# Rebalancing of the two-block MoE kernel: per-layernorm split of normalise work, first gate product on VectorE, reordered early transposes and score copy, and a new PSUM placement for the last half's down projection

A Trainium2 kernel in raw Bass, reviewed for correctness before it was run.

## The reference

~~~python
import numpy as np
import jax
import jax.numpy as jnp
def _softmax(x, axis=-1):
    return jax.nn.softmax(x, axis=axis)
def _gelu(x):
    return jax.nn.gelu(x, approximate=True)
def _silu(x):
    return jax.nn.silu(x)
def _sigmoid(x):
    return jax.nn.sigmoid(x)
def _layernorm(x, axis=-1, eps=1e-05):
    m = jnp.mean(x, axis=axis, keepdims=True)
    v = jnp.var(x, axis=axis, keepdims=True)
    return (x - m) / jnp.sqrt(v + eps)
def _scatter_add(tgt, idx, src, axis=0):
    return tgt.at[idx].add(src)
def _segment_sum(src, seg, n):
    return jax.ops.segment_sum(src, seg, n)
kernel_name = 'mk_xattn_ffn_d1_seqx_r8_4048bf'
def setup_inputs(seed: int=0):
    np.random.seed(seed)
    _w = jnp.asarray
    def _rec_inputs():
        import jax
        import jax.numpy as jnp
        _rk = jax.random.key(seed)
        x = -0.000125 + 0.9999 * jax.random.normal(jax.random.fold_in(_rk, 1), (4, 256, 256), jnp.float32)
        _lenS = 256 - jax.random.randint(jax.random.fold_in(_rk, 7), (4,), 0, max(1, 256 // 4) + 1, jnp.int32)
        _lenS2 = 256 - jax.random.randint(jax.random.fold_in(_rk, 8), (4,), 0, max(1, 256 // 4) + 1, jnp.int32)
        itok_BxS_13_99985 = jax.random.randint(jax.random.fold_in(_rk, 11), (4, 256), 13, 99986, jnp.int32)
        _ctx_2048P = jax.random.normal(jax.random.fold_in(_rk, 12), (4, 16, 256), jnp.float32)
        _ctx_2048c = jax.random.dirichlet(jax.random.fold_in(_rk, 512), 0.3 * jnp.ones((16,), jnp.float32), (4, 256))
        _ctx_2048t = jnp.einsum('bsk,bkd->bsd', _ctx_2048c, _ctx_2048P)
        _ctx_2048t = _ctx_2048t * jax.lax.rsqrt(jnp.mean(jnp.square(_ctx_2048t)) + 1e-12) * 0.953939
        ctx_2048 = 6.82029e-06 + 0.0200006 * (_ctx_2048t + 0.3 * jax.random.normal(jax.random.fold_in(_rk, 612), (4, 256, 256), jnp.float32))
        return (x, itok_BxS_13_99985, ctx_2048)
    x, itok_BxS_13_99985, ctx_2048 = _rec_inputs()
    def _L0_xattn_setup():
        import jax, jax.numpy as jnp
        import numpy as np
        B, S, D = (4, 512, 256)
        E = 4
        F = 1024 // E
        VOCAB = 12500
        key = jax.random.key(seed)
        k1, k2, k3, k4, k5 = jax.random.split(key, 5)
        hidden_states = jax.random.normal(k1, (B, S, D), dtype=jnp.float32)
        token_ids = jax.random.randint(k2, (B, S), 0, VOCAB, dtype=jnp.int64)
        Wg = jax.random.normal(k3, (E, F, D), dtype=jnp.float32) * 0.02
        Wu = jax.random.normal(k4, (E, F, D), dtype=jnp.float32) * 0.02
        Wd = jax.random.normal(k5, (E, D, F), dtype=jnp.float32) * 0.02
        return {'hidden_states': hidden_states, 'token_ids': token_ids, 'Wg': Wg, 'Wu': Wu, 'Wd': Wd}
    _L0_xattn_all = _L0_xattn_setup()
    _L0_xattn_in = {k: v for k, v in _L0_xattn_all.items() if k in ()}
    del _L0_xattn_all
    def _L0_ffn_setup():
        import jax, jax.numpy as jnp
        import numpy as np
        TOP_K = 2
        key = jax.random.key(seed)
        ks = jax.random.split(key, 5)
        B, T, D, E, H = (4, 256, 256, 8, 176)
        s = 1.0 / np.sqrt(D)
        sh = 1.0 / np.sqrt(H)
        return {'x': jax.random.normal(ks[0], (B, T, D), dtype=jnp.float32), 'Wg': jax.random.normal(ks[1], (E, D), dtype=jnp.float32) * s, 'W1': jax.random.normal(ks[2], (E, H, D), dtype=jnp.float32) * s, 'W2': jax.random.normal(ks[3], (E, H, D), dtype=jnp.float32) * s, 'W3': jax.random.normal(ks[4], (E, D, H), dtype=jnp.float32) * sh}
    _L0_ffn_all = _L0_ffn_setup()
    _L0_ffn_in = {k: v for k, v in _L0_ffn_all.items() if k in ('Wg', 'W1', 'W2', 'W3')}
    del _L0_ffn_all
    return {'x': x, 'itok_BxS_13_99985': itok_BxS_13_99985, 'ctx_2048': ctx_2048, 'L0_ffn_Wg': _L0_ffn_in['Wg'], 'L0_ffn_W1': _L0_ffn_in['W1'], 'L0_ffn_W2': _L0_ffn_in['W2'], 'L0_ffn_W3': _L0_ffn_in['W3']}
def reference(x, itok_BxS_13_99985, ctx_2048, L0_ffn_Wg, L0_ffn_W1, L0_ffn_W2, L0_ffn_W3):
    import jax
    import jax.numpy as jnp
    def _L0_xattn_ref(hidden_states, token_ids, Wg, Wu, Wd):
        import jax, jax.numpy as jnp
        import numpy as np
        B, S, D = (4, 512, 256)
        E = 4
        F = 1024 // E
        VOCAB = 12500
        tokens_per_expert = VOCAB // E
        tid = jnp.clip(token_ids, 0, VOCAB - 1)
        expert_ids = jnp.minimum(tid // tokens_per_expert, E - 1)
        out = jnp.zeros_like(hidden_states)
        for e in range(E):
            g = jax.nn.silu(jnp.einsum('bsd,fd->bsf', hidden_states, Wg[e]))
            u = jnp.einsum('bsd,fd->bsf', hidden_states, Wu[e])
            y = jnp.einsum('bsf,df->bsd', g * u, Wd[e])
            out = jnp.where((expert_ids == e)[..., None], y, out)
        return out
    def _L0_ffn_ref(x, Wg, W1, W2, W3):
        import jax, jax.numpy as jnp
        import numpy as np
        TOP_K = 2
        E = Wg.shape[0]
        scores = jnp.einsum('btd,ed->bte', x, Wg)
        topk_s, topk_i = jax.lax.top_k(scores, TOP_K)
        probs = jax.nn.softmax(topk_s, axis=-1)
        onehot = (topk_i[..., None] == jnp.arange(E)).astype(x.dtype)
        w = jnp.einsum('btk,btke->bte', probs, onehot)
        y = jnp.zeros_like(x)
        for e in range(E):
            h = jax.nn.silu(jnp.einsum('btd,hd->bth', x, W1[e])) * jnp.einsum('btd,hd->bth', x, W2[e])
            y = y + w[..., e:e + 1] * jnp.einsum('bth,dh->btd', h, W3[e])
        return y
    x = x + _L0_xattn_ref(_layernorm(x, axis=-1), itok_BxS_13_99985, ctx_2048, ctx_2048, ctx_2048)
    x = x + _L0_ffn_ref(_layernorm(x, axis=-1), L0_ffn_Wg, L0_ffn_W1, L0_ffn_W2, L0_ffn_W3)
    return x
_drawn_inputs = setup_inputs
def setup_inputs(seed=0):
    import zlib
    import numpy as np
    out = dict(_drawn_inputs(seed))
    spreads = {}
    factors = {}
    for name, (base, spread) in spreads.items():
        noise = np.random.default_rng([zlib.crc32(name.encode()), seed]).standard_normal(out[name].shape)
        drawn = base * np.exp(spread * noise) if base else spread * noise
        out[name] = jnp.asarray(drawn.astype(out[name].dtype))
    for name, factor in factors.items():
        out[name] = (out[name] * factor).astype(out[name].dtype)
    return out
~~~

## The kernel before

This version passed the check below.

~~~python
from contextlib import ExitStack
import concourse.bass as bass
from concourse import mybir
from concourse.alu_op_type import AluOpType as ALU
F32 = mybir.dt.float32
F32R = mybir.dt.float32r
I32 = mybir.dt.int32
U32 = mybir.dt.uint32
ACT = mybir.ActivationFunctionType
P = 128
TOKENS, D = 1024, 256
TILES = TOKENS // P
HALF_TILES = TILES // 2
HALF = HALF_TILES * P
KD = D // P
VOCAB, EXPERTS1, FF1 = 12500, 4, 256
EXPERTS2, FF2 = 8, 176
CHUNKS = (EXPERTS1 * FF1 // P, EXPERTS2 * FF2 // P)
ROWS = (P // EXPERTS1, P // EXPERTS2)
UP_COLS = (KD * P, 2 * KD * P)
PIECE = tuple(n + D for n in UP_COLS)
EPS = 1e-5
PER_EXPERT = VOCAB // EXPERTS1
LAG = 3
BUFFERS = 3
DVE_TILES = 2
RING = 5
WARM = 24
STEPS = [(b, h, c) for b in range(2) for h in range(2) for c in range(CHUNKS[b])]
FIRST = {(b, h): STEPS.index((b, h, 0)) for b in range(2) for h in range(2)}
LAST = {(b, h): FIRST[b, h] + CHUNKS[b] - 1 for b in range(2) for h in range(2)}
NSTEPS = len(STEPS)
WAYS = ((0, 1), (1, 0), (1, 1))
WAY_START = {(0, 1): 0, (1, 0): LAST[0, 0] + 1, (1, 1): LAST[0, 1] + 1}
STAGES = {
    "sum": (None, 1, 2),
    "statistics": (None, 2, 3),
    "inverse_deviation": (2, 3, 4),
    "normalise": (4, 3, 4),
    "transpose_tokens": ((7, 0), (6, 0), (6, 1)),
    "tokens_hi": (7, 5, 6),
    "tokens_lo": (6, 4, 6),
    "scores": (None, (7, 0), (7, 1)),
    "score_rows": (None, 7, 7),
    "transpose_scores": (None, (7, 1), (8, 0)),
    "best_two": (None, 7, 8),
    "tanh": (None, 7, 8),
    "softmax": (None, 7, 8),
    "transpose_gates": ((3, 0), (8, 1), (10, 1)),
    "gates_out": (2, 8, 9),
}
FIRST_PIECES = 4
SPLIT_AT = {1: ((0, 4), (0, 5)), 2: ((0, 6),), 3: ((0, 7),)}
SPLIT_AT |= {q: ((1, c),) for c, q in enumerate((6, 8, 10, 14))}
SPLIT_AT |= {FIRST[1, 0] + c - 4: ((1, c),) for c in range(4, CHUNKS[1])}
VECTOR_LO = ((0, 0), (0, 5), (0, 6), (0, 7))
LATE_LO = (1, 3)
ROUTER_STEP = 10
def due(stage, q, slot=None):
    found = []
    for way, at in zip(WAYS, STAGES[stage]):
        if at is not None and at == ((q - WAY_START[way]) if slot is None else (q - WAY_START[way], slot)):
            found.append(way)
    return found
C_IDENT, C_IOTA = 0, P
CONSTS = P + EXPERTS2
def ffn_moe(nc, x, token_ids, weights1, weights2, router, consts, out):
    x_v = x.rearrange("(p t) d -> p t d", t=TILES)
    out_v = out.rearrange("(p t) d -> p t d", t=TILES)
    ctx = ExitStack()
    with ctx:
        def sb(name, shape, dt=F32):
            return ctx.enter_context(nc.sbuf_tensor(name, shape, dt))
        def sem(name):
            return ctx.enter_context(nc.semaphore(name))
        x_sb = sb("x_sb", [P, TILES, D])
        x2_sb = sb("x2_sb", [P, TILES, D])
        norm = sb("norm", [P, HALF_TILES, D])
        out_sb = x_sb
        ids_sb = sb("ids_sb", [P, TILES], I32)
        consts_sb = sb("consts_sb", [P, CONSTS])
        router_raw = sb("router_raw", [P, KD, EXPERTS2])
        router_hl = sb("router_hl", [P, KD, 2, EXPERTS2], F32R)
        raw = sb("raw", [P, RING, PIECE[1]])
        warm_sb = sb("warm_sb", [P, HALF], mybir.dt.bfloat16)
        w_hi = (sb("w_hi1", [P, CHUNKS[0], PIECE[0]], F32R), sb("w_hi2", [P, CHUNKS[1], PIECE[1]], F32R))
        w_lo = (sb("w_lo1", [P, CHUNKS[0], PIECE[0]], F32R), sb("w_lo2", [P, CHUNKS[1], PIECE[1]], F32R))
        hT_hi = sb("hT_hi", [P, 2, KD, HALF], F32R)
        hT_lo = sb("hT_lo", [P, 2, KD, HALF], F32R)
        gate = sb("gate", [P, 2, HALF])
        gate_rows = sb("gate_rows", [P, TILES, P])
        silu = sb("silu", [P, BUFFERS, HALF])
        gated = sb("gated", [P, BUFFERS, HALF])
        act = sb("act", [P, BUFFERS, HALF])
        act_hi = sb("act_hi", [P, BUFFERS, HALF], F32R)
        act_lo = sb("act_lo", [P, BUFFERS, HALF], F32R)
        reached = sb("reached", [P, EXPERTS1 + 1, TILES])
        one_hot = sb("one_hot", [P, EXPERTS1, TILES])
        stats = sb("stats", [P, TILES, 6])
        mv = sb("mv", [P, TILES, 2])
        var = sb("var", [P, TILES])
        rstd = sb("rstd", [P, TILES])
        shift = sb("shift", [P, TILES])
        minus_mean = sb("minus_mean", [P, TILES])
        minus_half = sb("minus_half", [P, TILES])
        score_part = sb("score_part", [P, HALF_TILES, EXPERTS2])
        score = sb("score", [P, HALF_TILES, EXPERTS2])
        top = sb("top", [P, HALF_TILES, 8])
        top_i = sb("top_i", [P, HALF_TILES, 8], U32)
        score_rows = sb("score_rows", [2 * EXPERTS2, HALF])
        gap = sb("gap", [P, HALF_TILES])
        th = sb("th", [P, HALF_TILES])
        prob = sb("prob", [P, 2, HALF_TILES])
        pick = sb("pick", [P, 2, HALF_TILES, EXPERTS2])
        w_tok = sb("w_tok", [P, HALF_TILES, EXPERTS2])
        z = [ctx.enter_context(nc.psum_tensor(f"z{i}", [P, HALF], F32)) for i in range(4)]
        y = [[ctx.enter_context(nc.psum_tensor(f"y{h}{i}", [P, 2 * D], F32)) for i in range(2)] for h in range(2)]
        x_in = [sem(f"x_in{i}") for i in range(TILES // 2)]
        ids_in, consts_in, router_in = sem("ids_in"), sem("consts_in"), sem("router_in")
        w_in = [[sem(f"w_in{b}_{c}") for c in range(CHUNKS[b])] for b in range(2)]
        w_hi_done, w_lo_pool, w_lo_vector = sem("w_hi_done"), sem("w_lo_pool"), sem("w_lo_vector")
        router_hi_done, router_lo_done = sem("router_hi_done"), sem("router_lo_done")
        reached_done, one_hot_done, gate_rows_done = sem("reached_done"), sem("one_hot_done"), sem("gate_rows_done")
        gate_T, gate_done = sem("gate_T"), sem("gate_done")
        var_done, rstd_done = sem("var_done"), sem("rstd_done")
        norm_done, norm_T = sem("norm_done"), sem("norm_T")
        shift_done, norm_act = sem("shift_done"), sem("norm_act")
        hT_hi_done, hT_lo_done = sem("hT_hi_done"), sem("hT_lo_done")
        scored, score_rows_done, scores_T = sem("scored"), sem("score_rows_done"), sem("scores_T")
        gap_done, th_done = sem("gap_done"), sem("th_done")
        up_done, silu_done, gated_done, act_done = sem("up_done"), sem("silu_done"), sem("gated_done"), sem("act_done")
        act_hi_done, act_lo_done = sem("act_hi_done"), sem("act_lo_done")
        down_done, last_tiles, tile_ready = sem("down_done"), sem("last_tiles"), sem("tile_ready")
        warm_in, x2_done, out_ready, stored = sem("warm_in"), sem("x2_done"), sem("out_ready"), sem("stored")
        vector_chain = sem("vector_chain")
        block = ctx.enter_context(nc.Block())
        ident = consts_sb[:, C_IDENT:C_IDENT + P]
        iota = consts_sb[:, C_IOTA:C_IOTA + EXPERTS2]
        def piece_no(b, c):
            return b * CHUNKS[0] + c + 1
        def wait_lo(engine, b, c):
            vector = [p for p in VECTOR_LO if p <= (b, c)]
            if (b, c) in VECTOR_LO:
                engine.wait_ge(w_lo_vector, len(vector))
            else:
                engine.wait_ge(w_lo_pool, piece_no(b, c) - len(vector))
        def raw_piece(b, c):
            return raw[:, (piece_no(b, c) - 1) % RING, 0:PIECE[b]]
        def ln_no(b, h):
            return 2 * b + h
        LN_PARTS = ((0, range(0, 2)), (0, range(2, 4)), (1, range(4, 8)), (2, range(0, 4)), (3, range(4, 8)))
        def ln_part_no(n, t):
            return [i for i, (m, tiles) in enumerate(LN_PARTS) if m == n and t in tiles][0] + 1
        def gate_bank(b, h):
            return y[1][h] if b == 0 else y[h][0]
        def z_banks(q):
            return [z[q % 4]] if STEPS[q][0] == 0 else z[2 * (q % 2):2 * (q % 2) + 2]
        def act_place(q):
            return z_banks(q)[0][:] if STEPS[q][0] == 0 else act[:, q % BUFFERS, :]
        def tiles_of(h):
            return range(h * HALF_TILES, (h + 1) * HALF_TILES)
        @block.sync
        def _(sp):
            def load_piece(b, c):
                if piece_no(b, c) > RING:
                    n = piece_no(b, c) - RING - 1
                    wait_lo(sp, *((0, n) if n < CHUNKS[0] else (1, n - CHUNKS[0])))
                sp.dma_start(raw_piece(b, c), (weights1, weights2)[b][:, c, :]).then_inc(w_in[b][c], 16)
            def load_x(i):
                sp.dma_start(x_sb[:, 2 * i:2 * i + 2, :], x_v[:, 2 * i:2 * i + 2, :]).then_inc(x_in[i], 16)
            load_x(0)
            load_x(1)
            sp.dma_start(consts_sb[:], consts).then_inc(consts_in, 16)
            for c in range(3):
                load_piece(0, c)
            load_x(2)
            load_x(3)
            for c in range(3, CHUNKS[0]):
                load_piece(0, c)
            sp.dma_start(router_raw[:], router).then_inc(router_in, 16)
            for c in range(CHUNKS[1]):
                load_piece(1, c)
            for pair in range(TILES // 4):
                sp.wait_ge(out_ready, pair + 1)
                tiles = slice(2 * pair, 2 * pair + 2)
                sp.dma_start(out_v[:, tiles, :], out_sb[:, tiles, :]).then_inc(stored, 16)
            for i in (0, 2):
                t = HALF_TILES + i
                sp.wait_ge(tile_ready, i + 1)
                sp.dma_start(out_v[:, t, :], out_sb[:, t, :]).then_inc(stored, 16)
            sp.wait_ge(stored, 16 * (TILES // 4 + HALF_TILES))
        @block.gpsimd
        def _(pool):
            def weight_lo(b, c):
                pool.wait_ge(w_hi_done, piece_no(b, c))
                nc.gpsimd.tensor_tensor(w_lo[b][:, c, :], raw_piece(b, c), w_hi[b][:, c, :].bitcast(F32),
                                        ALU.subtract).then_inc(w_lo_pool, 1)
            def inverse_deviation(b, h):
                for part, (n, tiles) in enumerate(LN_PARTS):
                    if n == ln_no(b, h):
                        pool.wait_ge(var_done, part + 1)
                        cols = slice(tiles.start, tiles.stop)
                        nc.gpsimd.tensor_tensor(rstd[:, cols], var[:, cols], minus_half[:, cols], ALU.pow)\
                            .then_inc(rstd_done, 1)
            def scaled_mean(b, h):
                pool.wait_ge(rstd_done, ln_part_no(ln_no(b, h), h * HALF_TILES))
                cols = slice(h * HALF_TILES + DVE_TILES, (h + 1) * HALF_TILES)
                nc.gpsimd.tensor_tensor(shift[:, cols], minus_mean[:, cols], rstd[:, cols], ALU.mult).then_inc(shift_done, 1)
            nc.gpsimd.memset(minus_half[:], -0.5).then_inc(reached_done, 1)
            nc.gpsimd.memset(reached[:, 0, :], 1.0).then_inc(reached_done, 1)
            nc.gpsimd.memset(reached[:, EXPERTS1, :], 0.0).then_inc(reached_done, 1)
            pool.wait_ge(ids_in, 16)
            for e in range(1, EXPERTS1):
                nc.gpsimd.tensor_scalar(reached[:, e, :], ids_sb[:], float(e * PER_EXPERT), None, ALU.is_ge)\
                    .then_inc(reached_done, 1)
            pool.wait_ge(reached_done, EXPERTS1 + 2)
            nc.gpsimd.tensor_tensor(one_hot[:], reached[:, 0:EXPERTS1, :], reached[:, 1:, :], ALU.subtract)\
                .then_inc(one_hot_done, 1)
            inverse_deviation(0, 0)
            pool.wait_ge(w_lo_vector, 1)
            for c in range(FIRST_PIECES):
                if (0, c) not in VECTOR_LO:
                    weight_lo(0, c)
            for q, (b, h, c) in enumerate(STEPS):
                if b == 0:
                    pool.wait_ge(silu_done, q + 1)
                    if q >= BUFFERS:
                        pool.wait_ge(act_done, q - BUFFERS + 1)
                    if c == 0:
                        pool.wait_ge(gate_done, ln_no(b, h) + 1)
                    nc.gpsimd.tensor_tensor(gated[:, q % BUFFERS, :], silu[:, q % BUFFERS, :], gate[:, h, :], ALU.mult)\
                        .then_inc(gated_done, 1)
                for bb, hh in due("inverse_deviation", q):
                    inverse_deviation(bb, hh)
                    scaled_mean(bb, hh)
                if LATE_LO in SPLIT_AT.get(q - 1, ()):
                    weight_lo(*LATE_LO)
                for piece in SPLIT_AT.get(q, ()):
                    if piece not in VECTOR_LO and piece != LATE_LO:
                        weight_lo(*piece)
        @block.scalar
        def _(act_e):
            def weight_hi(b, c):
                act_e.wait_ge(w_in[b][c], 16)
                nc.scalar.copy(w_hi[b][:, c, :], raw_piece(b, c)).then_inc(w_hi_done, 1)
            def tokens_hi(b, h):
                for k in range(KD):
                    act_e.wait_ge(norm_T, KD * ln_no(b, h) + k + 1)
                    if b == 1 and k == 0:
                        act_e.wait_ge(up_done, LAST[0, h] + 1)
                    nc.scalar.copy(hT_hi[:, h, k, :], y[h][k][:]).then_inc(hT_hi_done, 1)
            def normalise_rest(b, h, src):
                act_e.wait_ge(shift_done, ln_no(b, h))
                act_e.wait_ge(rstd_done, ln_part_no(ln_no(b, h), h * HALF_TILES))
                act_e.wait_ge(norm_T, KD * ln_no(b, h))
                for i in range(DVE_TILES, HALF_TILES):
                    t = h * HALF_TILES + i
                    nc.scalar.activation(norm[:, i, :], src[:, t, :], ACT.Identity, bias=shift[:, t:t + 1],
                                         scale=rstd[:, t:t + 1]).then_inc(norm_act, 1)
            def gates_out(b, h):
                act_e.wait_ge(gate_T, ln_no(b, h) + 1)
                if b == 1:
                    act_e.wait_ge(gated_done, LAST[0, h] + 1)
                nc.scalar.copy(gate[:, h, :], gate_bank(b, h)[:]).then_inc(gate_done, 1)
            def round_act(q):
                act_e.wait_ge(act_done, q + 1)
                if q >= BUFFERS:
                    act_e.wait_ge(down_done, q - BUFFERS + 1)
                nc.scalar.copy(act_hi[:, q % BUFFERS, :], act_place(q)).then_inc(act_hi_done, 1)
            def spread_gates(h):
                t0 = h * HALF_TILES
                rows = gate_rows[:, t0:t0 + HALF_TILES, :].rearrange("p t (e r) -> p t e r", r=ROWS[0])
                picks = one_hot[:, :, t0:t0 + HALF_TILES].rearrange("p e t -> p t e").unsqueeze(3)
                nc.scalar.copy(rows, picks.to_broadcast([P, HALF_TILES, EXPERTS1, ROWS[0]]))\
                    .then_inc(gate_rows_done, 1)
            act_e.dma_start(ids_sb[:], token_ids).then_inc(ids_in, 16)
            nc.scalar.preload_act_table(ACT.Silu)
            weight_hi(0, 0)
            act_e.wait_ge(one_hot_done, 1)
            spread_gates(0)
            weight_hi(0, 1)
            weight_hi(0, 2)
            tokens_hi(0, 0)
            weight_hi(0, 3)
            gates_out(0, 0)
            spread_gates(1)
            for q, (b, h, c) in enumerate(STEPS):
                act_e.wait_ge(up_done, q + 1)
                if q >= BUFFERS:
                    act_e.wait_ge(act_done, q - BUFFERS + 1)
                nc.scalar.activation(silu[:, q % BUFFERS, :], z_banks(q)[0][:], ACT.Silu).then_inc(silu_done, 1)
                first_tokens = [way for way in due("tokens_hi", q) if way != (1, 1)]
                for way in first_tokens:
                    tokens_hi(*way)
                if q >= 1:
                    round_act(q - 1)
                if q == ROUTER_STEP:
                    act_e.wait_ge(router_in, 16)
                    nc.scalar.copy(router_hl[:, :, 0, :], router_raw[:]).then_inc(router_hi_done, 1)
                if not first_tokens:
                    for way in due("tokens_hi", q):
                        tokens_hi(*way)
                for _, hh in due("score_rows", q):
                    act_e.wait_ge(scored, hh + 1)
                    nc.scalar.copy(score_rows[:], y[hh][0][0:2 * EXPERTS2, :]).then_inc(score_rows_done, 1)
                for _, hh in due("tanh", q):
                    act_e.wait_ge(gap_done, hh + 1)
                    nc.scalar.activation(th[:], gap[:], ACT.Tanh, scale=0.5).then_inc(th_done, 1)
                for way in due("gates_out", q):
                    gates_out(*way)
                for piece in SPLIT_AT.get(q, ()):
                    weight_hi(*piece)
                for bb, hh in due("normalise", q):
                    normalise_rest(bb, hh, (x_sb, x2_sb)[bb])
            round_act(NSTEPS - 1)
            for i in (1, 3):
                t = HALF_TILES + i
                act_e.wait_ge(tile_ready, i + 1)
                act_e.dma_start(out_v[:, t, :], out_sb[:, t, :]).then_inc(stored, 16)
        @block.vector
        def _(dve):
            chain = [0]
            def link(ins):
                chain[0] += 1
                ins.then_inc(vector_chain, 1)
                dve.wait_ge(vector_chain, chain[0])
            def statistics(b, h, src):
                for n, tiles in LN_PARTS:
                    if n == ln_no(b, h):
                        for t in tiles:
                            if b == 0 and t % 2 == 0:
                                dve.wait_ge(x_in[t // 2], 16)
                            last = nc.vector.bn_stats(stats[:, t, :], src[:, t, :])
                        link(last)
                        for t in tiles:
                            last = nc.vector.bn_aggr(mv[:, t, :], stats[:, t, :])
                        link(last)
                        cols = slice(tiles.start, tiles.stop)
                        if ln_no(b, h):
                            nc.vector.tensor_scalar(minus_mean[:, cols], mv[:, cols, 0], -1.0, None, ALU.mult)
                        nc.vector.tensor_scalar(var[:, cols], mv[:, cols, 1], EPS, None, ALU.add).then_inc(var_done, 1)
            def normalise(b, h, src):
                if ln_no(b, h):
                    dve.wait_ge(norm_T, KD * ln_no(b, h))
                for i, t in list(enumerate(tiles_of(h)))[:DVE_TILES if ln_no(b, h) else HALF_TILES]:
                    dve.wait_ge(rstd_done, ln_part_no(ln_no(b, h), t))
                    nc.vector.tensor_scalar(norm[:, i, :], src[:, t, :], mv[:, t, 0:1], rstd[:, t:t + 1],
                                            ALU.subtract, ALU.mult).then_inc(norm_done, 1)
            def tokens_lo(b, h):
                for k in range(KD):
                    dve.wait_ge(hT_hi_done, KD * ln_no(b, h) + k + 1)
                    nc.vector.tensor_tensor(hT_lo[:, h, k, :], y[h][k][:], hT_hi[:, h, k, :].bitcast(F32),
                                            ALU.subtract).then_inc(hT_lo_done, 1)
            def add_bank(h, i, src, dst, done):
                t = h * HALF_TILES + 2 * i
                nc.vector.tensor_tensor(dst[:, t:t + 2, :].rearrange("p t d -> p (t d)"), y[h][i][:],
                                        src[:, t:t + 2, :].rearrange("p t d -> p (t d)"), ALU.add).then_inc(done, 1)
            def add_block(b, h, src, dst, done):
                dve.wait_ge(down_done, LAST[b, h] + 1)
                for i in range(2):
                    add_bank(h, i, src, dst, done)
            def best_two(h):
                dve.wait_ge(scores_T, h + 1)
                sc = y[h][1][:, 0:HALF_TILES * 2 * EXPERTS2].rearrange("p (t a e) -> p t a e", a=2, e=EXPERTS2)
                link(nc.vector.tensor_copy(score_part[:], sc[:, :, 1, :]))
                link(nc.vector.tensor_tensor(score[:], sc[:, :, 0, :], score_part[:], ALU.add))
                for i in range(HALF_TILES):
                    last = nc.vector.max(top[:, i, :], score[:, i, :])
                link(last)
                for i in range(HALF_TILES):
                    last = nc.vector.max_index(top_i[:, i, :], top[:, i, :], score[:, i, :])
                link(last)
                nc.vector.tensor_tensor(gap[:], top[:, :, 1], top[:, :, 0], ALU.subtract).then_inc(gap_done, 1)
                for j in range(2):
                    last = nc.vector.tensor_tensor(
                        pick[:, j, :, :], iota.unsqueeze(1).to_broadcast([P, HALF_TILES, EXPERTS2]),
                        top_i[:, :, j:j + 1].to_broadcast([P, HALF_TILES, EXPERTS2]), ALU.is_equal)
                link(last)
            def softmax_gates(h):
                dve.wait_ge(th_done, h + 1)
                for j, s in enumerate((-0.5, 0.5)):
                    last = nc.vector.tensor_scalar(prob[:, j, :], th[:], s, 0.5, ALU.mult, ALU.add)
                link(last)
                for j in range(2):
                    last = nc.vector.tensor_tensor(
                        pick[:, j, :, :], pick[:, j, :, :],
                        prob[:, j, :].unsqueeze(2).to_broadcast([P, HALF_TILES, EXPERTS2]), ALU.mult)
                link(last)
                link(nc.vector.tensor_tensor(w_tok[:], pick[:, 0, :, :], pick[:, 1, :, :], ALU.add))
                for i, t in enumerate(tiles_of(h)):
                    nc.vector.tensor_copy(gate_rows[:, t, :].rearrange("p (e r) -> p e r", r=ROWS[1]),
                                          w_tok[:, i, :].unsqueeze(2).to_broadcast([P, EXPERTS2, ROWS[1]]))\
                        .then_inc(gate_rows_done, 1)
            def act_low(q):
                dve.wait_ge(act_hi_done, q + 1)
                if q >= BUFFERS:
                    dve.wait_ge(down_done, q - BUFFERS + 1)
                i = q % BUFFERS
                nc.vector.tensor_tensor(act_lo[:, i, :], act_place(q), act_hi[:, i, :].bitcast(F32), ALU.subtract)\
                    .then_inc(act_lo_done, 1)
            def weight_lo(b, c):
                dve.wait_ge(w_hi_done, piece_no(b, c))
                nc.vector.tensor_tensor(w_lo[b][:, c, :], raw_piece(b, c), w_hi[b][:, c, :].bitcast(F32),
                                        ALU.subtract).then_inc(w_lo_vector, 1)
            nc.vector.memset(warm_sb[:], 0.0).then_inc(warm_in, 1)
            statistics(0, 0, x_sb)
            normalise(0, 0, x_sb)
            for c in range(FIRST_PIECES):
                if (0, c) in VECTOR_LO:
                    weight_lo(0, c)
            tokens_lo(0, 0)
            statistics(0, 1, x_sb)
            for q, (b, h, c) in enumerate(STEPS):
                i = q % BUFFERS
                if q == FIRST[1, 0]:
                    act_low(q - 1)
                if b == 1:
                    dve.wait_ge(up_done, q + 1)
                    if c == 0:
                        dve.wait_ge(gate_done, ln_no(b, h) + 1)
                    nc.vector.tensor_tensor(z_banks(q)[1][:], gate[:, h, :], z_banks(q)[1][:], ALU.mult)\
                        .then_inc(gated_done, 1)
                if q >= 1 and q != FIRST[1, 0]:
                    act_low(q - 1)
                dve.wait_ge(gated_done, q + 1)
                if b == 1:
                    dve.wait_ge(silu_done, q + 1)
                factors = (gated[:, i, :], z_banks(q)[0][:]) if b == 0 else (z_banks(q)[1][:], silu[:, i, :])
                nc.vector.tensor_tensor(act_place(q), *factors, ALU.mult).then_inc(act_done, 1)
                for piece in SPLIT_AT.get(q, ()):
                    if piece in VECTOR_LO:
                        weight_lo(*piece)
                if q == ROUTER_STEP:
                    dve.wait_ge(router_hi_done, 1)
                    nc.vector.tensor_tensor(router_hl[:, :, 1, :], router_raw[:], router_hl[:, :, 0, :].bitcast(F32),
                                            ALU.subtract).then_inc(router_lo_done, 1)
                for _, hh in due("sum", q):
                    add_block(0, hh, x_sb, x2_sb, x2_done)
                for _, hh in due("statistics", q):
                    dve.wait_ge(x2_done, 2 * hh + 2)
                    statistics(1, hh, x2_sb)
                for bb, hh in due("normalise", q):
                    normalise(bb, hh, (x_sb, x2_sb)[bb])
                for way in due("tokens_lo", q):
                    tokens_lo(*way)
                for _, hh in due("best_two", q):
                    best_two(hh)
                for _, hh in due("softmax", q):
                    softmax_gates(hh)
                if q == LAST[1, 0] + LAG + 1:
                    add_block(1, 0, x2_sb, out_sb, out_ready)
            act_low(NSTEPS - 1)
            for i in range(HALF_TILES):
                t = HALF_TILES + i
                dve.wait_ge(last_tiles, 2 * (i // 2) + 2)
                nc.vector.tensor_tensor(out_sb[:, t, :], y[1][i // 2][:, (i % 2) * D:(i % 2 + 1) * D], x2_sb[:, t, :],
                                        ALU.add).then_inc(tile_ready, 1)
        @block.tensor
        def _(pe):
            def transpose_gates(b, h, bank):
                for i, t in enumerate(tiles_of(h)):
                    pe.wait_ge(gate_rows_done, h + 1 if b == 0 else 2 + t + 1)
                    last = nc.tensor.transpose(bank[:, i * P:(i + 1) * P], gate_rows[:, t, :], ident)
                last.then_inc(gate_T, 1)
            def transpose_tokens(b, h):
                for k in range(KD):
                    for i in range(HALF_TILES):
                        n = ln_no(b, h)
                        if n == 0:
                            pe.wait_ge(norm_done, i + 1)
                        elif i < DVE_TILES:
                            pe.wait_ge(norm_done, HALF_TILES + DVE_TILES * (n - 1) + i + 1)
                        else:
                            pe.wait_ge(norm_act, (HALF_TILES - DVE_TILES) * (n - 1) + i - DVE_TILES + 1)
                        last = nc.tensor.transpose(y[h][k][:, i * P:(i + 1) * P], norm[:, i, k * P:(k + 1) * P], ident)
                    last.then_inc(norm_T, 1)
            def route_scores(h):
                pe.wait_ge(hT_hi_done, KD * ln_no(1, h) + KD)
                pe.wait_ge(router_lo_done, 1)
                pe.wait_ge(hT_lo_done, KD * ln_no(1, h) + 1)
                for k in range(KD):
                    nc.tensor.matmul(y[h][0][0:2 * EXPERTS2, :], router_hl[:, k, :, :].rearrange("p a e -> p (a e)"),
                                     hT_hi[:, h, k, :], start=(k == 0), stop=False, skip_group_check=True)
                pe.wait_ge(hT_lo_done, KD * ln_no(1, h) + KD)
                for k in range(KD):
                    last = nc.tensor.matmul(y[h][0][0:EXPERTS2, :], router_hl[:, k, 0, :], hT_lo[:, h, k, :],
                                            start=False, stop=(k == KD - 1), skip_group_check=True)
                last.then_inc(scored, 1)
            def transpose_scores(h):
                pe.wait_ge(score_rows_done, h + 1)
                for i in range(HALF_TILES):
                    last = nc.tensor.transpose(y[h][1][:, i * 2 * EXPERTS2:(i + 1) * 2 * EXPERTS2],
                                               score_rows[:, i * P:(i + 1) * P], ident[0:2 * EXPERTS2, 0:2 * EXPERTS2])
                last.then_inc(scores_T, 1)
            def up(q):
                b, h, c = STEPS[q]
                wait_lo(pe, b, c)
                if q >= len(z) and b == 0:
                    pe.wait_ge(act_lo_done, q - len(z) + 1)
                elif b == 1 and q < FIRST[1, 0] + 2:
                    pe.wait_ge(act_lo_done, 2 * q - FIRST[1, 0] - 2)
                elif b == 1:
                    pe.wait_ge(act_done, q - 1)
                for m, bank in enumerate(z_banks(q)):
                    def product(w, tokens, k, **flags):
                        cols = slice((m * KD + k) * P, (m * KD + k + 1) * P)
                        return nc.tensor.matmul(bank[:], w[b][:, c, cols], tokens[:, h, k, :], **flags)
                    for k in range(KD):
                        if c == 0 and m == 0:
                            pe.wait_ge(hT_hi_done, KD * ln_no(b, h) + k + 1)
                        product(w_hi, hT_hi, k, start=(k == 0), stop=False)
                        product(w_lo, hT_hi, k, start=False, stop=False)
                    for k in range(KD):
                        if c == 0 and m == 0:
                            pe.wait_ge(hT_lo_done, KD * ln_no(b, h) + k + 1)
                        last = product(w_hi, hT_lo, k, start=False, stop=(k == KD - 1))
                last.then_inc(up_done, 1)
            def down(q):
                b, h, c = STEPS[q]
                pe.wait_ge(act_lo_done, q + 1)
                wd = slice(UP_COLS[b], PIECE[b])
                for i in range(HALF_TILES):
                    rows = slice(i * P, (i + 1) * P)
                    o = y[h][i // 2][:, (i % 2) * D:(i % 2 + 1) * D]
                    first = c == 0 and i % 2 == 0
                    for j, (a, w) in enumerate(((act_lo, w_hi), (act_hi, w_lo), (act_hi, w_hi))):
                        last = nc.tensor.matmul(o, a[:, q % BUFFERS, rows], w[b][:, c, wd], start=(first and j == 0),
                                                stop=(c == CHUNKS[b] - 1 and j == 2), skip_group_check=True)
                    if q == NSTEPS - 1:
                        last.then_inc(last_tiles, 1)
                if q < NSTEPS - 1:
                    last.then_inc(down_done, 1)
            def warm():
                for _ in range(WARM):
                    nc.tensor.matmul(z[3][:], warm_sb[:, 0:P], warm_sb[:], start=True, stop=True)
            def stages(q, slot):
                for way in due("transpose_gates", q, slot):
                    transpose_gates(*way, gate_bank(*way))
                for bb, hh in due("transpose_tokens", q, slot):
                    if bb == 0:
                        pe.wait_ge(gate_done, 2)
                    else:
                        pe.wait_ge(x2_done, 2 * hh + 2)
                    transpose_tokens(bb, hh)
                for _, hh in due("scores", q, slot):
                    route_scores(hh)
                for _, hh in due("transpose_scores", q, slot):
                    transpose_scores(hh)
            pe.wait_ge(warm_in, 1)
            warm()
            pe.wait_ge(consts_in, 16)
            transpose_gates(0, 0, gate_bank(0, 0))
            transpose_tokens(0, 0)
            for q in range(NSTEPS + LAG):
                if q < NSTEPS:
                    up(q)
                stages(q, 0)
                if q >= LAG:
                    b, h, c = STEPS[q - LAG]
                    if c == 0:
                        if b == 0:
                            pe.wait_ge(hT_lo_done, KD * ln_no(0, h) + KD)
                        else:
                            pe.wait_ge(gate_done, ln_no(1, h) + 1)
                    down(q - LAG)
                stages(q, 1)
def kernel(x, itok_BxS_13_99985, ctx_2048, L0_ffn_Wg, L0_ffn_W1, L0_ffn_W2, L0_ffn_W3):
    import numpy as np
    import concourse.bacc as bacc
    from concourse.bass_utils import run_bass_kernel_spmd
    c1, c2 = CHUNKS
    ctx = np.asarray(ctx_2048)
    up1 = ctx.reshape(EXPERTS1, c1, ROWS[0], KD, P).transpose(4, 1, 3, 0, 2).reshape(P, c1, KD * P)
    down1 = ctx.reshape(EXPERTS1, D, c1, ROWS[0]).transpose(0, 3, 2, 1).reshape(P, c1, D)
    ups2 = [np.asarray(w).reshape(EXPERTS2, c2, ROWS[1], KD, P).transpose(4, 1, 3, 0, 2).reshape(P, c2, KD * P)
            for w in (L0_ffn_W1, L0_ffn_W2)]
    down2 = np.asarray(L0_ffn_W3).reshape(EXPERTS2, D, c2, ROWS[1]).transpose(0, 3, 2, 1).reshape(P, c2, D)
    consts = np.zeros((P, CONSTS), np.float32)
    consts[:, C_IDENT:C_IDENT + P] = np.eye(P)
    consts[:, C_IOTA:] = np.arange(EXPERTS2)
    arrays = {
        "x_dram": np.ascontiguousarray(np.asarray(x).reshape(TOKENS, D)),
        "token_ids_dram": np.ascontiguousarray(np.asarray(itok_BxS_13_99985).reshape(P, TILES)),
        "weights1_dram": np.ascontiguousarray(np.concatenate([up1, down1], axis=2)),
        "weights2_dram": np.ascontiguousarray(np.concatenate([*ups2, down2], axis=2)),
        "router_dram": np.ascontiguousarray(np.asarray(L0_ffn_Wg).reshape(EXPERTS2, KD, P).transpose(2, 1, 0)),
        "consts_dram": consts,
    }
    nc = bacc.Bacc("TRN2", target_bir_lowering=False, num_devices=1)
    ins = [nc.dram_tensor(n, a.shape, mybir.dt.from_np(a.dtype), kind="ExternalInput").ap() for n, a in arrays.items()]
    out = nc.dram_tensor("out_dram", (TOKENS, D), F32, kind="ExternalOutput").ap()
    ffn_moe(nc, *ins, out)
    r = run_bass_kernel_spmd(nc, [arrays], core_ids=[0])
    return r.results[0]["out_dram"].reshape(np.asarray(x).shape)
~~~

## The change

The change shortens the start, the middle and the tail of the kernel. `DVE_TILES` becomes a per-layernorm tuple, the gate product of step 0 moves from GpSimd to VectorE, and the variance of the second half is deferred until after the first activation product. Token transposes begin before the gate transpose, and the split of piece (1, 3) moves to step 12. The last half's down projection gives each of its four token tiles a PSUM bank of its own, so each tile can be added and stored as soon as its matmuls finish.

~~~diff
--- before.py
+++ after.py
@@ -22,9 +22,12 @@
 EPS = 1e-5
 PER_EXPERT = VOCAB // EXPERTS1
 LAG = 3
 BUFFERS = 3
-DVE_TILES = 2
+DVE_TILES = (4, 0, 2, 2)
+ACT_TILES = [0]
+for n in range(4):
+    ACT_TILES.append(ACT_TILES[n] + 4 - DVE_TILES[n])
 RING = 5
 WARM = 24
 STEPS = [(b, h, c) for b in range(2) for h in range(2) for c in range(CHUNKS[b])]
 FIRST = {(b, h): STEPS.index((b, h, 0)) for b in range(2) for h in range(2)}
@@ -50,12 +53,11 @@
     "gates_out": (2, 8, 9),
 }
 FIRST_PIECES = 4
 SPLIT_AT = {1: ((0, 4), (0, 5)), 2: ((0, 6),), 3: ((0, 7),)}
-SPLIT_AT |= {q: ((1, c),) for c, q in enumerate((6, 8, 10, 14))}
+SPLIT_AT |= {q: ((1, c),) for c, q in enumerate((6, 8, 10, 12))}
 SPLIT_AT |= {FIRST[1, 0] + c - 4: ((1, c),) for c in range(4, CHUNKS[1])}
 VECTOR_LO = ((0, 0), (0, 5), (0, 6), (0, 7))
-LATE_LO = (1, 3)
 ROUTER_STEP = 10
 def due(stage, q, slot=None):
     found = []
     for way, at in zip(WAYS, STAGES[stage]):
@@ -131,9 +133,9 @@
         up_done, silu_done, gated_done, act_done = sem("up_done"), sem("silu_done"), sem("gated_done"), sem("act_done")
         act_hi_done, act_lo_done = sem("act_hi_done"), sem("act_lo_done")
         down_done, last_tiles, tile_ready = sem("down_done"), sem("last_tiles"), sem("tile_ready")
         warm_in, x2_done, out_ready, stored = sem("warm_in"), sem("x2_done"), sem("out_ready"), sem("stored")
-        vector_chain = sem("vector_chain")
+        gated_vector, vector_chain = sem("gated_vector"), sem("vector_chain")
         block = ctx.enter_context(nc.Block())
         ident = consts_sb[:, C_IDENT:C_IDENT + P]
         iota = consts_sb[:, C_IOTA:C_IOTA + EXPERTS2]
         def piece_no(b, c):
@@ -154,10 +156,18 @@
         def gate_bank(b, h):
             return y[1][h] if b == 0 else y[h][0]
         def z_banks(q):
             return [z[q % 4]] if STEPS[q][0] == 0 else z[2 * (q % 2):2 * (q % 2) + 2]
+        def vector_gates(q):
+            return q == 0 or STEPS[q][0] == 1
+        def gated_no(q):
+            return sum(vector_gates(i) == vector_gates(q) for i in range(q + 1))
         def act_place(q):
             return z_banks(q)[0][:] if STEPS[q][0] == 0 else act[:, q % BUFFERS, :]
+        def y_place(b, h, i):
+            if (b, h) == (1, 1):
+                return (y[1][0], y[0][0], y[1][1], y[0][1])[i][:, 0:D]
+            return y[h][i // 2][:, (i % 2) * D:(i % 2 + 1) * D]
         def tiles_of(h):
             return range(h * HALF_TILES, (h + 1) * HALF_TILES)
         @block.sync
         def _(sp):
@@ -203,9 +213,9 @@
                         nc.gpsimd.tensor_tensor(rstd[:, cols], var[:, cols], minus_half[:, cols], ALU.pow)\
                             .then_inc(rstd_done, 1)
             def scaled_mean(b, h):
                 pool.wait_ge(rstd_done, ln_part_no(ln_no(b, h), h * HALF_TILES))
-                cols = slice(h * HALF_TILES + DVE_TILES, (h + 1) * HALF_TILES)
+                cols = slice(h * HALF_TILES + DVE_TILES[ln_no(b, h)], (h + 1) * HALF_TILES)
                 nc.gpsimd.tensor_tensor(shift[:, cols], minus_mean[:, cols], rstd[:, cols], ALU.mult).then_inc(shift_done, 1)
             nc.gpsimd.memset(minus_half[:], -0.5).then_inc(reached_done, 1)
             nc.gpsimd.memset(reached[:, 0, :], 1.0).then_inc(reached_done, 1)
             nc.gpsimd.memset(reached[:, EXPERTS1, :], 0.0).then_inc(reached_done, 1)
@@ -221,23 +231,21 @@
             for c in range(FIRST_PIECES):
                 if (0, c) not in VECTOR_LO:
                     weight_lo(0, c)
             for q, (b, h, c) in enumerate(STEPS):
-                if b == 0:
+                if b == 0 and not vector_gates(q):
                     pool.wait_ge(silu_done, q + 1)
                     if q >= BUFFERS:
                         pool.wait_ge(act_done, q - BUFFERS + 1)
-                    if c == 0:
+                    if c == 0 or vector_gates(q - 1):
                         pool.wait_ge(gate_done, ln_no(b, h) + 1)
                     nc.gpsimd.tensor_tensor(gated[:, q % BUFFERS, :], silu[:, q % BUFFERS, :], gate[:, h, :], ALU.mult)\
                         .then_inc(gated_done, 1)
                 for bb, hh in due("inverse_deviation", q):
                     inverse_deviation(bb, hh)
                     scaled_mean(bb, hh)
-                if LATE_LO in SPLIT_AT.get(q - 1, ()):
-                    weight_lo(*LATE_LO)
                 for piece in SPLIT_AT.get(q, ()):
-                    if piece not in VECTOR_LO and piece != LATE_LO:
+                    if piece not in VECTOR_LO:
                         weight_lo(*piece)
         @block.scalar
         def _(act_e):
             def weight_hi(b, c):
@@ -252,22 +260,25 @@
             def normalise_rest(b, h, src):
                 act_e.wait_ge(shift_done, ln_no(b, h))
                 act_e.wait_ge(rstd_done, ln_part_no(ln_no(b, h), h * HALF_TILES))
                 act_e.wait_ge(norm_T, KD * ln_no(b, h))
-                for i in range(DVE_TILES, HALF_TILES):
+                for i in range(DVE_TILES[ln_no(b, h)], HALF_TILES):
                     t = h * HALF_TILES + i
                     nc.scalar.activation(norm[:, i, :], src[:, t, :], ACT.Identity, bias=shift[:, t:t + 1],
                                          scale=rstd[:, t:t + 1]).then_inc(norm_act, 1)
             def gates_out(b, h):
                 act_e.wait_ge(gate_T, ln_no(b, h) + 1)
                 if b == 1:
-                    act_e.wait_ge(gated_done, LAST[0, h] + 1)
+                    act_e.wait_ge(gated_done, gated_no(LAST[0, h]))
                 nc.scalar.copy(gate[:, h, :], gate_bank(b, h)[:]).then_inc(gate_done, 1)
             def round_act(q):
                 act_e.wait_ge(act_done, q + 1)
                 if q >= BUFFERS:
                     act_e.wait_ge(down_done, q - BUFFERS + 1)
                 nc.scalar.copy(act_hi[:, q % BUFFERS, :], act_place(q)).then_inc(act_hi_done, 1)
+            def score_rows_out(h):
+                act_e.wait_ge(scored, h + 1)
+                nc.scalar.copy(score_rows[:], y[h][0][0:2 * EXPERTS2, :]).then_inc(score_rows_done, 1)
             def spread_gates(h):
                 t0 = h * HALF_TILES
                 rows = gate_rows[:, t0:t0 + HALF_TILES, :].rearrange("p t (e r) -> p t e r", r=ROWS[0])
                 picks = one_hot[:, :, t0:t0 + HALF_TILES].rearrange("p e t -> p t e").unsqueeze(3)
@@ -291,8 +302,11 @@
                 nc.scalar.activation(silu[:, q % BUFFERS, :], z_banks(q)[0][:], ACT.Silu).then_inc(silu_done, 1)
                 first_tokens = [way for way in due("tokens_hi", q) if way != (1, 1)]
                 for way in first_tokens:
                     tokens_hi(*way)
+                for _, hh in due("score_rows", q):
+                    if hh == 0:
+                        score_rows_out(hh)
                 if q >= 1:
                     round_act(q - 1)
                 if q == ROUTER_STEP:
                     act_e.wait_ge(router_in, 16)
@@ -300,10 +314,10 @@
                 if not first_tokens:
                     for way in due("tokens_hi", q):
                         tokens_hi(*way)
                 for _, hh in due("score_rows", q):
-                    act_e.wait_ge(scored, hh + 1)
-                    nc.scalar.copy(score_rows[:], y[hh][0][0:2 * EXPERTS2, :]).then_inc(score_rows_done, 1)
+                    if hh == 1:
+                        score_rows_out(hh)
                 for _, hh in due("tanh", q):
                     act_e.wait_ge(gap_done, hh + 1)
                     nc.scalar.activation(th[:], gap[:], ACT.Tanh, scale=0.5).then_inc(th_done, 1)
                 for way in due("gates_out", q):
@@ -323,27 +337,31 @@
             def link(ins):
                 chain[0] += 1
                 ins.then_inc(vector_chain, 1)
                 dve.wait_ge(vector_chain, chain[0])
+            def moments(b, tiles, src):
+                for t in tiles:
+                    if b == 0 and t % 2 == 0:
+                        dve.wait_ge(x_in[t // 2], 16)
+                    last = nc.vector.bn_stats(stats[:, t, :], src[:, t, :])
+                link(last)
+                for t in tiles:
+                    last = nc.vector.bn_aggr(mv[:, t, :], stats[:, t, :])
+                link(last)
+            def variances(n, tiles):
+                cols = slice(tiles.start, tiles.stop)
+                if n:
+                    nc.vector.tensor_scalar(minus_mean[:, cols], mv[:, cols, 0], -1.0, None, ALU.mult)
+                nc.vector.tensor_scalar(var[:, cols], mv[:, cols, 1], EPS, None, ALU.add).then_inc(var_done, 1)
             def statistics(b, h, src):
                 for n, tiles in LN_PARTS:
                     if n == ln_no(b, h):
-                        for t in tiles:
-                            if b == 0 and t % 2 == 0:
-                                dve.wait_ge(x_in[t // 2], 16)
-                            last = nc.vector.bn_stats(stats[:, t, :], src[:, t, :])
-                        link(last)
-                        for t in tiles:
-                            last = nc.vector.bn_aggr(mv[:, t, :], stats[:, t, :])
-                        link(last)
-                        cols = slice(tiles.start, tiles.stop)
-                        if ln_no(b, h):
-                            nc.vector.tensor_scalar(minus_mean[:, cols], mv[:, cols, 0], -1.0, None, ALU.mult)
-                        nc.vector.tensor_scalar(var[:, cols], mv[:, cols, 1], EPS, None, ALU.add).then_inc(var_done, 1)
+                        moments(b, tiles, src)
+                        variances(n, tiles)
             def normalise(b, h, src):
                 if ln_no(b, h):
                     dve.wait_ge(norm_T, KD * ln_no(b, h))
-                for i, t in list(enumerate(tiles_of(h)))[:DVE_TILES if ln_no(b, h) else HALF_TILES]:
+                for i, t in list(enumerate(tiles_of(h)))[:DVE_TILES[ln_no(b, h)]]:
                     dve.wait_ge(rstd_done, ln_part_no(ln_no(b, h), t))
                     nc.vector.tensor_scalar(norm[:, i, :], src[:, t, :], mv[:, t, 0:1], rstd[:, t:t + 1],
                                             ALU.subtract, ALU.mult).then_inc(norm_done, 1)
             def tokens_lo(b, h):
@@ -408,26 +426,34 @@
             for c in range(FIRST_PIECES):
                 if (0, c) in VECTOR_LO:
                     weight_lo(0, c)
             tokens_lo(0, 0)
-            statistics(0, 1, x_sb)
+            moments(0, tiles_of(1), x_sb)
             for q, (b, h, c) in enumerate(STEPS):
                 i = q % BUFFERS
-                if q == FIRST[1, 0]:
+                low_first = 1 <= q <= FIRST[1, 0]
+                if low_first:
                     act_low(q - 1)
-                if b == 1:
+                if vector_gates(q):
                     dve.wait_ge(up_done, q + 1)
                     if c == 0:
                         dve.wait_ge(gate_done, ln_no(b, h) + 1)
-                    nc.vector.tensor_tensor(z_banks(q)[1][:], gate[:, h, :], z_banks(q)[1][:], ALU.mult)\
-                        .then_inc(gated_done, 1)
-                if q >= 1 and q != FIRST[1, 0]:
+                    bank = z_banks(q)[b]
+                    if b == 0:
+                        dve.wait_ge(silu_done, q + 1)
+                    nc.vector.tensor_tensor(bank[:], gate[:, h, :], bank[:], ALU.mult).then_inc(gated_vector, 1)
+                if q >= 1 and not low_first:
                     act_low(q - 1)
-                dve.wait_ge(gated_done, q + 1)
-                if b == 1:
+                if vector_gates(q):
+                    dve.wait_ge(gated_vector, gated_no(q))
                     dve.wait_ge(silu_done, q + 1)
-                factors = (gated[:, i, :], z_banks(q)[0][:]) if b == 0 else (z_banks(q)[1][:], silu[:, i, :])
+                    factors = bank[:], silu[:, i, :]
+                else:
+                    dve.wait_ge(gated_done, gated_no(q))
+                    factors = gated[:, i, :], z_banks(q)[0][:]
                 nc.vector.tensor_tensor(act_place(q), *factors, ALU.mult).then_inc(act_done, 1)
+                if q == 0:
+                    variances(ln_no(0, 1), tiles_of(1))
                 for piece in SPLIT_AT.get(q, ()):
                     if piece in VECTOR_LO:
                         weight_lo(*piece)
                 if q == ROUTER_STEP:
@@ -446,35 +472,34 @@
                 for _, hh in due("best_two", q):
                     best_two(hh)
                 for _, hh in due("softmax", q):
                     softmax_gates(hh)
-                if q == LAST[1, 0] + LAG + 1:
+                if q == LAST[1, 0] + LAG:
                     add_block(1, 0, x2_sb, out_sb, out_ready)
             act_low(NSTEPS - 1)
             for i in range(HALF_TILES):
                 t = HALF_TILES + i
-                dve.wait_ge(last_tiles, 2 * (i // 2) + 2)
-                nc.vector.tensor_tensor(out_sb[:, t, :], y[1][i // 2][:, (i % 2) * D:(i % 2 + 1) * D], x2_sb[:, t, :],
-                                        ALU.add).then_inc(tile_ready, 1)
+                dve.wait_ge(last_tiles, i + 1)
+                nc.vector.tensor_tensor(out_sb[:, t, :], y_place(1, 1, i), x2_sb[:, t, :], ALU.add)\
+                    .then_inc(tile_ready, 1)
         @block.tensor
         def _(pe):
             def transpose_gates(b, h, bank):
                 for i, t in enumerate(tiles_of(h)):
                     pe.wait_ge(gate_rows_done, h + 1 if b == 0 else 2 + t + 1)
                     last = nc.tensor.transpose(bank[:, i * P:(i + 1) * P], gate_rows[:, t, :], ident)
                 last.then_inc(gate_T, 1)
-            def transpose_tokens(b, h):
+            def transpose_tokens(b, h, part=range(HALF_TILES)):
                 for k in range(KD):
-                    for i in range(HALF_TILES):
+                    for i in part:
                         n = ln_no(b, h)
-                        if n == 0:
-                            pe.wait_ge(norm_done, i + 1)
-                        elif i < DVE_TILES:
-                            pe.wait_ge(norm_done, HALF_TILES + DVE_TILES * (n - 1) + i + 1)
+                        if i < DVE_TILES[n]:
+                            pe.wait_ge(norm_done, sum(DVE_TILES[:n]) + i + 1)
                         else:
-                            pe.wait_ge(norm_act, (HALF_TILES - DVE_TILES) * (n - 1) + i - DVE_TILES + 1)
+                            pe.wait_ge(norm_act, ACT_TILES[n] + i - DVE_TILES[n] + 1)
                         last = nc.tensor.transpose(y[h][k][:, i * P:(i + 1) * P], norm[:, i, k * P:(k + 1) * P], ident)
-                    last.then_inc(norm_T, 1)
+                    if i == HALF_TILES - 1:
+                        last.then_inc(norm_T, 1)
             def route_scores(h):
                 pe.wait_ge(hT_hi_done, KD * ln_no(1, h) + KD)
                 pe.wait_ge(router_lo_done, 1)
                 pe.wait_ge(hT_lo_done, KD * ln_no(1, h) + 1)
@@ -518,12 +543,14 @@
             def down(q):
                 b, h, c = STEPS[q]
                 pe.wait_ge(act_lo_done, q + 1)
                 wd = slice(UP_COLS[b], PIECE[b])
-                for i in range(HALF_TILES):
+                for i in (0, 2, 1, 3) if c == 0 and (b, h) == (1, 1) else range(HALF_TILES):
                     rows = slice(i * P, (i + 1) * P)
-                    o = y[h][i // 2][:, (i % 2) * D:(i % 2 + 1) * D]
-                    first = c == 0 and i % 2 == 0
+                    o = y_place(b, h, i)
+                    first = c == 0 and (i % 2 == 0 or (b, h) == (1, 1))
+                    if c == 0 and (b, h) == (1, 1) and i == 1:
+                        pe.wait_ge(out_ready, 2)
                     for j, (a, w) in enumerate(((act_lo, w_hi), (act_hi, w_lo), (act_hi, w_hi))):
                         last = nc.tensor.matmul(o, a[:, q % BUFFERS, rows], w[b][:, c, wd], start=(first and j == 0),
                                                 stop=(c == CHUNKS[b] - 1 and j == 2), skip_group_check=True)
                     if q == NSTEPS - 1:
@@ -548,10 +575,11 @@
                     transpose_scores(hh)
             pe.wait_ge(warm_in, 1)
             warm()
             pe.wait_ge(consts_in, 16)
+            transpose_tokens(0, 0, (0, 1))
             transpose_gates(0, 0, gate_bank(0, 0))
-            transpose_tokens(0, 0)
+            transpose_tokens(0, 0, (2, 3))
             for q in range(NSTEPS + LAG):
                 if q < NSTEPS:
                     up(q)
                 stages(q, 0)
~~~

## The check

The check is the build for the chip, then a run in the instruction-level simulator with its race detector on. The run must end, and the outputs must be finite and agree with the reference within bounds. The ways it can end:

A. it passes
B. a data race: two accesses to the same memory (SBUF, PSUM or DRAM) that nothing orders, a PSUM bank conflict among them
C. a semaphore race: a wait that different increments can meet, or an increment or clear that is not ordered with a wait and can change what the wait sees
D. deadlock or hang: instructions wait on each other for ever, whether the build finds the cycle, the simulator stops, or the run times out
E. NaN or inf turns up in an output or on the way
F. wrong values: finite, but they differ from the reference by more than the check allows
G. a read of memory that was never written or still holds another tile's data, or an access out of bounds
H. the build refuses the kernel: no space, an operand or instruction that the hardware rules do not allow, or a check of the builder such as low-precision accumulation
I. the chip stops the program with an error

## The review, before the run

Steps: block 0 is q 0–7 and 8–15; block 1 is q 16–26 and 27–37.

**New output placement (least trusted).** `y_place(1, 1, i)` reuses `y[0][0]` and `y[0][1]`, which hold the sums of (1, 0).
- Those sums finish with down(26) in PE trip 29. VectorE adds them at q = 29 after `down_done` ≥ 27 and raises `out_ready` to 2.
- down(27) runs in PE trip 30 in the order 0, 2, 1, 3 and waits `out_ready, 2` before tile 1, so tiles 1 and 3 are both covered.
- Tiles 0 and 2 use `y[1][0]` and `y[1][1]`. These are free after `gate_done` ≥ 4 and after `best_two(1)`, which precedes the gate rows that PE transposes.
- No cycle: VectorE trip 29 needs up(29), `act_hi_done` 29 and down(26). down(26) needs `act_lo_done` 27, given in VectorE trip 27. None of these needs trip 30.
- Start flags: each tile starts its own bank at c = 0, j = 0, so no start clears another open group.
- Tail: at q = 37 the tiles run 0..3 with one `last_tiles` increment each. `last_tiles, i + 1` matches, and VectorE reads a different bank from the one PE is writing.

**Gate product at q = 0.** VectorE overwrites `z[0]` in place.
- It first waits `up_done` 1, `gate_done` 1 and `silu_done` 1, so ScalarE has finished reading the bank.
- The second product waits `gated_vector` 1. Each instruction has one PSUM input.
- `silu[:, 0]` is rewritten at q = 3 after `act_done` 1.

**Counts for the split semaphores.** GpSimd raises `gated_done` for q = 1..15, and `gated_no(q)` is q there. `gates_out` waits for 7 and 15. `gated_vector` is 1 at q = 0 and q − 14 from q = 16. GpSimd's first product at q = 1 waits on `gate_done` through `vector_gates(q - 1)`.

**Normalise counts.** `ACT_TILES` is [0, 0, 4, 6, 8].
- `norm_done` thresholds are 1–4 (LN 0), 5–6 (LN 2) and 7–8 (LN 3). `norm_act` thresholds are 1–4, 5–6 and 7–8 for LN 1, 2 and 3. Both match the increments.
- For LN 1, `shift` covers columns 4:8, and `variances` writes `minus_mean` over the same columns. No column is unwritten.
- ScalarE's reads of `x_sb` tiles 4 and 5 follow the DMA through `var_done`, `rstd_done` and `shift_done`.
- `norm` is reused only after `norm_T` ≥ 2, 4 and 6.

**Deferred variance.** `moments` links both statistics passes before the loop. `variances` raises `var_done` to 3 after product 0. GpSimd needs it at q = 2, and VectorE's progress to that point does not depend on that result.

**Split transposes.** The (0, 1) part ends at i = 1 and raises nothing. The (2, 3) part raises `norm_T` once per k, for a total of 2. The gate transpose between them goes to `y[1][0]`, a different bank.

**Piece (1, 3) at q = 12.** ScalarE and GpSimd still handle pieces in order, so the `w_hi_done` threshold of 12 and `w_lo_pool` threshold of 8 hold. Its ring slot waits on piece (0, 6), finished at q = 2. GpSimd waits for the end of ScalarE's trip 12, which needs `act_done` 12 and `down_done` 9 and nothing from GpSimd's trip 13.

**Score rows before `round_act(14)`.** ScalarE waits `scored` 1. PE trip 15 reaches it with `act_lo_done` 12 and `hT_lo_done` 6, both from VectorE trip 12. ScalarE's `round_act(14)` is not among the needs, so there is no cycle.

**Numerics.** The q = 0 product is only reassociated by a 0/1 gate. Two LN 1 tiles move to the ScalarE form already used for the other two, with rounding at the fp32 level. The hi/lo splitting is untouched.

**Build.** About 64 semaphores, no new tensors, and PSUM still at eight banks.

Chances: A 91%, B 3%, C 1%, D 2%, E 0.5%, F 1.5%, G 0.5%, H 0.3%, I 0.2%.

Forecast: A.

## The result

The version passed the check. It also gave the right result on a Trainium2 chip.

## Why

The steps are q 0–7 and 8–15 in block 0, then 16–26 and 27–37 in block 1. PE runs `down(q - LAG)` in trip q. The version passed. The orderings below are counted from the code. Every slip named was not run.

**The borrowed banks.** `y_place` puts tiles 1 and 3 of the last half in `y[0][0]` and `y[0][1]`, which still hold the sums of (1, 0).
- The only order between VectorE's reading and PE's overwriting is `pe.wait_ge(out_ready, 2)`, before tile 1 of `down(27)` in trip 30. Tile 3 comes later in PE order.
- Waiting for 1 would have left `y[0][1]` unordered.

**Why that wait ends.** In PE's code `down(26)` (trip 29) comes first, then `up(30)`, then the wait in `down(27)`. VectorE's add sits in its trip 29 and needs `down_done` 27 and `up_done` 30, both raised earlier in PE order.
- An add in VectorE trip 31 would have needed `up_done` 32, which PE raises only after that wait. That would have been a deadlock.

**Start flags.** With one tile per bank, `first = c == 0 and (i % 2 == 0 or (b, h) == (1, 1))` starts all four groups.
- Under the old flag, tiles 1 and 3 would have added onto the sums of (1, 0), because the written-bits of those columns were still set (the Trainium skill, "PSUM — Partial Sum Buffer").
- Separate banks also make `dve.wait_ge(last_tiles, i + 1)` sound. With two tiles in one bank, VectorE could read tile 0 while PE wrote tile 1.

**The product of step 0.** VectorE overwrites `z[0]` in place, the bank from which ScalarE computes the silu. The added `dve.wait_ge(silu_done, q + 1)` precedes the write.
- Without it a read and a write of one bank are unordered.
- The second product waits on `gated_vector` for the first.

**Two counters.** GpSimd raises `gated_done` for q = 1–15, so `gated_no(q)` is q there. `gated_vector` is 1 at q = 0 and q − 14 from q = 16.
- A wait left at `q + 1` on `gated_done` would have been one too high, and at q = 15 it could not have been met.

**Layernorm counts.** `norm_done` rises by 4, 0, 2, 2 and `norm_act` by 0, 4, 2, 2. The thresholds use `sum(DVE_TILES[:n])` and `ACT_TILES[n]`, giving 5–6 for layernorm 2 on both semaphores.
- The old `norm_act` formula with 2, kept alone for layernorm 2, would have had it wait for `norm_act` 3 and 4, which layernorm 1 already reaches, so PE could have transposed stale tiles.

**Split transposes.** `if i == HALF_TILES - 1` lets only the (2, 3) part raise `norm_T`, once per k.
- An increment from the first part would have let ScalarE copy `y[0][0]` before tiles 2 and 3 were in it.

**Deferred variance.** GpSimd waits for `var_done` 3 in its trip 2. VectorE raises it in trip 0.
- In VectorE trip 3 it would have come after a wait for `gated_done` 3, which GpSimd raises in its trip 3, after its own wait. That would have been a deadlock.

**Score rows.** The copy for half 0 now precedes `round_act(14)`. PE's trip 15 scores need `act_lo_done` 12 and `hT_lo_done` 6, neither of which needs that rounding.

**Numbers.** Layernorm 1 uses the scale-and-bias form for all four tiles, where two used it before. The result stayed within bounds.

No run leaves out a single wait, so the evidence does not settle which waits are strictly needed, nor whether the change saves time.

## On a chip

A simulator pass leaves open the chip's own engine timing, and the PSUM page says that colliding reads near the edge of an overlap can return wrong data without an error. The right result on the chip shows that the output came out right under the timing it met; that other timings hold rests on the waits in the code.

## The review in hindsight

The forecast was right. The deciding step was the one on the new placement: "down(27) runs in PE trip 30 in the order 0, 2, 1, 3 and waits `out_ready, 2` before tile 1, so tiles 1 and 3 are both covered", followed by the check that VectorE trip 29 needs nothing from PE trip 30. The start flags and the per-layernorm thresholds were worked out with numbers as well.

One link was left out. "`gates_out` waits for 7 and 15" gives the counts correctly, but the product of q = 0 is on VectorE and is no longer in that count. For `gates_out(1, 0)`, the read of `gate[:, 0, :]` at q = 0 is covered by other waits: ScalarE's earlier `round_act(0)` waits for `act_done` 1, which VectorE raises after its `gated_vector` wait, and GpSimd waits for the same `act_done` 1 at q = 3, before it can raise `gated_done` to 7. The conclusion stands, but that link was not stated.

## What to carry to other kernels

When work moves from one engine to another, list every wait on the old engine's counter, recompute each threshold with numbers, and ask what now protects the buffers that the moved instruction reads and writes. When an accumulator moves into a bank that another group has used, check at least three things: the wait for the last reader, a start flag on the new group's first matmul that clears no other open group's bits in that bank, and that the reader's own path needs nothing that comes after the wait. When one count is split by phase, replace the formula by prefix sums and test the first phase after the change of split.
